# A change to a kernel

A Trainium2 kernel in raw Bass. Each change is traced through the code before it is run; then its result is given, and at the end why.

## The inputs

The reference program's inputs, by name, type and shape:

~~~text
x: float32 [3125, 256]
src: int32 [100000]
dst: int32 [100000]
edge_attr_32: float32 [100000, 32]
edge_type_3: int32 [100000]
L0_gnn_W_layer: float32 [256, 256]
L0_gnn_b_layer: float32 [256]
L0_gnn_w_a1: float32 [1, 256]
L0_gnn_b_a1: float32 [1]
L0_gnn_w_a2: float32 [1, 256]
L0_gnn_b_a2: float32 [1]
L0_ffn_attention_mask: float32 [8, 1, 1, 256]
L0_ffn_wr: float32 [256, 1]
L0_ffn_br: float32 [1]
L0_ffn_w1: float32 [256, 1024]
L0_ffn_b1: float32 [1024]
L0_ffn_w2: float32 [1024, 256]
L0_ffn_b2: float32 [256]
L1_gnn_weights: float32 [3, 3, 256, 256]
L1_gnn_roots: float32 [3, 256, 256]
L1_gnn_biases: float32 [3, 256]
L1_gnn_edge_w: float32 [32, 256]
L1_gnn_edge_b: float32 [256]
L1_ffn_Wr: float32 [256, 8]
L1_ffn_br: float32 [8]
L1_ffn_W1: float32 [8, 256, 512]
L1_ffn_b1: float32 [8, 512]
L1_ffn_W2: float32 [8, 512, 256]
L1_ffn_b2: float32 [8, 256]
L1_ffn_gamma: float32 [256]
L1_ffn_beta: float32 [256]
~~~

## The kernel

This version passes the check below. Parts that the changes do not touch are left out, as marked.

~~~python
import math
from contextlib import ExitStack
import concourse.bass as bass
from concourse import mybir
FP32 = mybir.dt.float32
BF16 = mybir.dt.bfloat16
FP16 = mybir.dt.float16
INT32 = mybir.dt.int32
ALU = mybir.AluOpType
ACT = mybir.ActivationFunctionType
X_AXIS = mybir.AxisListType.X
ds = bass.ds
P = 128
N = 3125
D = 256
# ... lines 16 to 19 left out
EP, EC = 125, 800
R = 3
F_ATTR = 32
LAYERS = 3
# ... lines 24 to 27 left out
BKT_A, BKT_B = NT, R * NT
def slots_tiles(buckets):
    return -(-((E + buckets * (P - 1)) // P) // 8) * 8
TA, TB = slots_tiles(BKT_A), slots_tiles(BKT_B)
QB = TB // 4
TURN = 8
# ... lines 34 to 36 left out
assert TB // 4 % TURN == 6
assert TA // 4 == EC // 4 + 2
W_SRC, W_SEG = 32, 33
RW = 34
MID = N // 2
HC = D + 2
AC = D + 1
def build(nc, t, out):
    ctx = ExitStack()
    with ctx:
# ... lines 47 to 49 left out
        def S(name):
            if name not in sems:
                sems[name] = ctx.enter_context(nc.semaphore(name))
            return sems[name]
        def turns(h):
            return (TB // 4 - h + TURN - 1) // TURN
# ... lines 56 to 59 left out
        def landed_before(l, h):
            return (64 * turns_G(h) if h < 5 else 0) + l * 64 * ((TB // 4 - h + XG - 1) // XG)
# ... lines 62 to 64 left out
        def kept_before(l, h):
            return l * 16 * ((TB // 4 - h + EW - 1) // EW)
# ... lines 67 to 70 left out
        class Steps:
            def __init__(self, eng, name):
                self.eng, self.name, self.n = eng, name, 0
            def did(self, ins):
                ins.then_inc(S(self.name), 1)
                self.n += 1
            def settle(self):
                self.eng.wait_ge(S(self.name), self.n)
            def run(self, ins):
                self.did(ins)
                self.settle()
# ... lines 82 to 86 left out
        x_mem = sb("x_mem", [P, NT * D])
        x_sb = x_mem.rearrange("p (t d) -> p t d", d=D)
# ... lines 89 to 92 left out
        acc_mem = sb("acc_mem", [P, (BKT_B + 1) * AC])
        acc = acc_mem.rearrange("p (w c) -> p w c", c=AC)
        sort_mem = sb("sort_mem", [P, 7 * EC])
        keyA, keyB = (sort_mem[:EP, k * EC // 2:(k + 1) * EC // 2].bitcast(BF16) for k in range(2))
        dstm, segp = (sort_mem[:EP, (1 + k) * EC:(2 + k) * EC] for k in range(2))
        itemB = sort_mem[:EP, 3 * EC:5 * EC].rearrange("p (c e) -> p c e", c=2)
        tileA = sort_mem[:EP, 5 * EC:6 * EC]
        addrB = sort_mem[:, 6 * EC:7 * EC].bitcast(INT32)
        winpA, winpB = sb("winpA", [1, TA // 4], INT32), sb("winpB", [1, TB // 4], INT32)
# ... lines 102 to 117 left out
        raw = [acc_mem[:EP, k * EC:(k + 1) * EC].bitcast(INT32) for k in range(5)]
        src_i, dst_i, rel_i, hi_i, lo_i = raw
        o = 5 * EC
        cnt = acc_mem[:, o:o + EC]; o += EC
        cum = acc_mem[:, o:o + EC]; o += EC
        zeros = acc_mem[:, o:o + EC]; o += EC
        base_sb = acc_mem[:, o:o + 8 * BKT_B]; o += 8 * BKT_B
        base_r = acc_mem[:, o:o + 8 * BKT_B]; o += 8 * BKT_B
        base_p = [acc_mem[:, o + k * 4 * BKT_B:o + (k + 1) * 4 * BKT_B].bitcast(BF16) for k in range(3)]; o += 12 * BKT_B
        slotf = acc_mem[:EP, o:o + EC]; o += EC
        loA = acc_mem[:EP, o:o + EC // 2].bitcast(FP16); o += EC // 2
        iotaT = acc_mem[:, o:o + TB]; o += TB
        iota_h = acc_mem[:, o:o + TA // 2].bitcast(FP16); o += TA // 2
        winge = acc_mem[:, o:o + TB]; o += TB
        winbc = acc_mem[:, o:o + TB]; o += TB
        fill = acc_mem[:, o:o + 8 * RW]; o += 8 * RW
        kring = acc_mem[:, o:o + 4 * 192].bitcast(BF16).rearrange("p (k c) -> p k c", k=4); o += 4 * 192
        prod = [acc_mem[:EP, o + k * 384:o + (k + 1) * 384] for k in range(2)]; o += 2 * 384
        slotg = acc_mem[:EP, o:o + 40]; o += 40
        pick = acc_mem[:EP, o:o + 80].bitcast(BF16); o += 80
        lone = acc_mem[:EP, o:o + 2 * 256].bitcast(FP16).rearrange("p (h k s) -> p h k s", h=2, k=4); o += 2 * 256
        lput = acc_mem[:EP, o:o + 2 * 512].bitcast(FP16).rearrange("p (h k v s) -> p h k v s", h=2, k=4, v=2); o += 2 * 512
        acc_end = (BKT_B + 1) * AC
# ... lines 141 to 144 left out
        erec_mem = xnt_mem[:EP, o:o + 40 * RW]; o += 40 * RW
# ... lines 146 to 149 left out
        slot_i, row_i = (xnt_mem[:EP, o + k * 20:o + (k + 1) * 20].bitcast(INT32) for k in range(2)); o += 40
# ... lines 151 to 168 left out
        gidx = z(3136, 20, INT32).rearrange("p (h k) -> p h k", h=5)
# ... lines 170 to 173 left out
        o = (BKT_A + 1) * AC
        ta1 = acc_mem[:, o:o + TA]; o += TA
        tm = acc_mem[:, o:o + TA]; o += TA
        tx = acc_mem[:, o:o + TA]; o += TA
        ty = acc_mem[:, o:o + TA]; o += TA
        pay = acc_mem[:, o:o + 20 * HC].rearrange("p (h k c) -> p h k c", h=5, k=4); o += 20 * HC
        assert o <= acc_end
        stB = sort_mem[:, 0:80 * RW].rearrange("p (u c w) -> p u c w", u=4, c=20)
        stB_i = sort_mem[:, 80 * RW:80 * RW + 80].bitcast(INT32).rearrange("p (u c) -> p u c", u=4)
        assert 80 * RW + 80 <= 6 * EC
        a1 = small[:, 330:355]
        a2 = small[:, 355:380]
        gmin = small[:, 430:432]
        stats = small[:, 64:214].rearrange("p (t c) -> p t c", c=6)
        mv = small[:, 214:264].rearrange("p (t c) -> p t c", c=2)
        sd = small[:, 264:289]
        rs = small[:, 289:314]
        w_row = acc_mem[:, 0:NP_]
        o = NP_
        w1_sb = acc_mem[:, o:o + 2 * HID].rearrange("p (k f) -> p k f", k=2); o += 2 * HID
        w2_sb = acc_mem[:, o:o + 8 * D].rearrange("p (j d) -> p j d", d=D); o += 8 * D
        hid_sb = acc_mem[:, o:o + 2 * 8 * 512].rearrange("p (h j n) -> p h j n", h=2, j=8); o += 2 * 8 * 512
        seen = acc_mem[:, o:o + NP_ // 2].bitcast(BF16); o += NP_ // 2
        ycol = acc_mem[:, o:o + 2 * D].rearrange("p (h d) -> p h d", h=2); o += 2 * D
        assert o <= acc_end
        xt = xt_mem[:, 0:2 * NP_].rearrange("p (k n) -> p k n", k=2)
        tok_w = small[:, 330:355]
        n_gt = small[:, 355:430].rearrange("p (c t) -> p c t", c=3)
        coef = small[:, 432:457]
        real = small[:, 457:458]
        b1_sb = small[:, 460:468]
        br_sb = small[:, 468:469]
        low = z(0, P)
        w_turn = z(P, P)
        lw = xt_mem[:, 0:LAYERS * 8 * D].rearrange("p (l m d) -> p l m d", l=LAYERS, m=8)
        rec_mem = [x_mem[:, 16 * D + k * 4 * RW:16 * D + (k + 1) * 4 * RW] for k in range(TURN)]
        rec, reci = ([(m_ if dt == FP32 else m_.bitcast(dt)).rearrange("p (k w) -> p k w", k=4) for m_ in rec_mem]
                     for dt in (FP32, INT32))
        at = z(512, 256).rearrange("p (h n) -> p h n", h=2)
        oneh = z(1024, 1024).rearrange("p (h k s) -> p h k s", h=2, k=4)
        msg = z(2048, 8 * AC).rearrange("p (h k c) -> p h k c", h=2, k=4)
        we = z(4240, D)
        wb = z(4496, 128, BF16)
        one16 = z(4624, 64, BF16)
        be_f = z(4688, D)
# ... lines 219 to 225 stand in the diff
        ew = [x_mem[:, k * 4 * D:(k + 1) * 4 * D].rearrange("p (k d) -> p k d", k=4) for k in range(EW)]
        turned = sort_mem[:, 0:8 * D].rearrange("p (h n) -> p h n", h=2)
        flat = sort_mem[:, 8 * D:16 * D].rearrange("p (h m d) -> p h m d", h=2, m=4)
        inv = small[:, 320:395]
        biased = z(5000, D)
        gate = small[:, 0:64]
        wr_sb = small[:, 470:486].rearrange("p (k e) -> p k e", k=2)
        recB_d = dram("recB_d", [P * TB, RW])
        edge_d = dram("edge_d", [EP, EC * RW])
        h_d = dram("h_d", [NP_, HC])
        pay_d = dram("pay_d", [P, TA * HC])
        x_d = dram("x_d", [NP_, D])
        ew_d = dram("ew_d", [P, TB * D])
        x2_d = dram("x2_d", [NP_, D])
        tok_d = dram("tok_d", [1, NP_])
        baseB_d, baseA_d = dram("baseB_d", [3, EC * BKT_B], BF16), dram("baseA_d", [3, EC * BKT_A], BF16)
        SORT_B = dict(nb=BKT_B, T=TB, cols=5, bodies=EC // 20, key=keyB, base_d=baseB_d, winp=winpB, n=0)
        SORT_A = dict(nb=BKT_A, T=TA, cols=10, bodies=EC // 40, key=keyA, base_d=baseA_d, winp=winpA, n=1)
        GROUPS_B, GROUPS_A = EC // 5, EC // 10
        BODIES = EC // 20
        def hot(s, k, q):
            width = s["cols"] * s["nb"]
            return held[:, ds(q * width, width)] if s["n"] else kring[:, k, :width]
        def hot_late(k):
            return kringL[:, k, :5 * BKT_B]
        block = ctx.enter_context(nc.Block())
        @block.sync
        def _(sp):
            for dst, name in ((src_i, "src"), (dst_i, "dst"), (rel_i, "edge_type_3")):
                sp.dma_start(dst, t[name].rearrange("(p c) -> p c", c=EC)).then_inc(S("ids_loaded"), 16)
            x_rows = t["x"][0:(NT - 1) * P, :].rearrange("(t p) d -> p t d", p=P)
            sp.wait_ge(S("x_zeroed"), 1)
            sp.dma_start(x_sb[:, 0:NT - 1, :], x_rows).then_inc(S("x_loaded"), 16)
            sp.dma_start(x_sb[0:LAST, NT - 1, :], t["x"][(NT - 1) * P:N, :]).then_inc(S("x_loaded"), 16)
            sp.dma_start(wl, t["W_layer_t"].rearrange("(k p) d -> p k d", p=P)).then_inc(S("att_w_loaded"), 16)
            for k, name in enumerate(("L0_gnn_b_layer", "L0_gnn_w_a1", "L0_gnn_w_a2")):
                sp.dma_start(vecs[:, k, :], t[name].rearrange("(a d) -> a d", a=1).broadcast_to([P, D]))\
                    .then_inc(S("att_w_loaded"), 16)
            for k, name in enumerate(("L0_gnn_b_a1", "L0_gnn_b_a2")):
# ... lines 265 to 268 left out
            for q in range(0, TB // 8, 27):
                n = min(27, TB // 8 - q)
                sp.dma_start(rows8[:, q:q + n, :], fill.rearrange("p (a c) -> p a c", a=1).broadcast_to([P, n, 8 * RW]))\
# ... lines 272 to 276 left out
                    h, turn = j % 5, 2 * i + j // 5
                    sp.wait_ge(S(f"landed{h}"), turn * 64 + 64)
                    sp.dma_start(pay_d[:, ds((10 * i + j) * 4 * HC, 4 * HC)],
                                 pay[:, h, :, :].rearrange("p k c -> p (k c)")).then_inc(S(f"kept{h}"), 16)
            looped(sp, TA // 40, keep)
            keep(TA // 40, TA // 4 % 10)
            sp.wait_ge(S("addr_ready"), BODIES)
            for u in range(2):
                sp.wait_ge(S(f"edges_stored{u}"), BODIES // 2 * 16)
            def stage_edges(n):
                for u in range(4):
                    if due(n * 320):
                        sp.wait_ge(S(f"edges_put{u}"), n * 320)
                        sp.sem_inc(S("passed"), 1)
                    i = 4 * n + u
                    sp.dma_start(stB[:EP, u, :, :].rearrange("p c w -> p (c w)"),
                                 edge_d[:, ds(i * 20 * RW, 20 * RW)]).then_inc(S(f"fed{4 + u}"), 16)
                    sp.dma_start(stB_i[:EP, u, :], addrB[:EP, ds(i * 20, 20)]).then_inc(S(f"fed{4 + u}"), 16)
            looped(sp, BODIES // 4, stage_edges)
            for k in range(4):
                sp.dma_start(we[32 * k:32 * k + 32, :], t["L1_gnn_edge_w"]).then_inc(S("edge_w_loaded"), 16)
            sp.dma_start(be_f, t["L1_gnn_edge_b"].rearrange("(a d) -> a d", a=1).broadcast_to([P, D]))\
                .then_inc(S("edge_w_loaded"), 16)
            sp.wait_ge(S("x2_ready"), 1)
            sp.dma_start(x2_d.rearrange("(t p) d -> p t d", p=P), x_sb).then_inc(S("x2_moved"), 16)
            for l in range(LAYERS):
                for r in range(R):
                    sp.dma_start(lw[:, l, 2 * r:2 * r + 2, :], t["L1_gnn_weights"][l, r].rearrange("(k p) d -> p k d", p=P))\
                        .then_inc(S("layer_w_loaded"), 16)
                sp.dma_start(lw[:, l, 6:8, :], t["L1_gnn_roots"][l].rearrange("(k p) d -> p k d", p=P))\
                    .then_inc(S("layer_w_loaded"), 16)
            sp.dma_start(vecs[:, 0:LAYERS, :], t["L1_gnn_biases"].rearrange("(a l) d -> a l d", a=1).broadcast_to([P, LAYERS, D]))\
                .then_inc(S("layer_w_loaded"), 16)
            recs = recB_d.rearrange("(p t) w -> p (t w)", p=P)
            for l in range(LAYERS):
                for t0 in range(0, NT, 5):
                    if l:
                        sp.wait_ge(S("updated"), (l - 1) * NT + t0 + 5)
                    else:
                        sp.wait_ge(S("state_ready"), t0 // 5 + 1)
# ... lines 317 to 323 stand in the diff
                    if Q >= TURN:
                        if l == 0:
                            sp.wait_ge(S("attr_packed"), Q - TURN + 1)
                        x_ = (Q - TURN) % XG
                        sp.wait_ge(S(f"landed{x_}"), landed_before(l, x_) + (Q - TURN) // XG * 64 + 64)
                        sp.wait_ge(S("seg_ready"), l * QB + Q - TURN + 1)
                    sp.dma_start(rec[h].rearrange("p k w -> p (k w)"),
                                 recs[:, Q * 4 * RW:(Q + 1) * 4 * RW]).then_inc(S(f"fed{h}"), 16)
                def store_ew(Q):
                    sp.wait_ge(S("ew_copied"), 2 * Q + 2)
                    sp.dma_start(ew_d[:, Q * 4 * D:(Q + 1) * 4 * D], ew[Q % EW].rearrange("p k d -> p (k d)"))\
                        .then_inc(S(f"ew_moved{Q % EW}"), 16)
                def load_ew(Q):
                    if Q < EW:
                        sp.wait_ge(S(f"ew_moved{Q}"), kept_before(l, Q))
                    sp.wait_ge(S("multiplied"), l * 2 * QB + max(0, 2 * Q - 2 * EW + 2))
                    sp.dma_start(ew[Q % EW].rearrange("p k d -> p (k d)"), ew_d[:, Q * 4 * D:(Q + 1) * 4 * D])\
                        .then_inc(S(f"ew_moved{Q % EW}"), 16)
                lag = LAG if l == 0 else EW
                for Q in range(QB + lag):
                    if Q < QB:
                        feed(Q)
                    if Q >= lag and l == 0:
                        store_ew(Q - lag)
                    elif Q >= lag:
                        load_ew(Q - lag)
            sp.wait_ge(S("multiplied"), LAYERS * 2 * QB)
            sp.wait_ge(S("seg_ready"), LAYERS * QB)
            sp.wait_ge(S("rec_turned"), QB)
            sp.dma_start(x_sb, x2_d.rearrange("(t p) d -> p t d", p=P)).then_inc(S("x2_moved"), 16)
            sp.wait_ge(S("x3_ready"), 1)
            sp.dma_start(wr_sb, t["L1_ffn_Wr"].rearrange("(k p) e -> p k e", p=P)).then_inc(S("gate_w_loaded"), 16)
            sp.dma_start(gate[0:1, 0:8], t["L1_ffn_br"].rearrange("(a e) -> a e", a=1)).then_inc(S("gate_w_loaded"), 16)
            for k, name in ((2, "L1_ffn_gamma"), (3, "L1_ffn_beta")):
                sp.dma_start(vecs[:, k, :], t[name].rearrange("(a d) -> a d", a=1).broadcast_to([P, D]))\
                    .then_inc(S("norm_w_loaded"), 16)
            sp.wait_ge(S("chosen"), 1)
            for c in range(2):
                e = sp.value_load(gate[0:1, 62 + c:63 + c].bitcast(INT32), min_val=0, max_val=NE - 1)
                sp.dma_start(w1_sb[:, :, c * FE:(c + 1) * FE],
                             t["L1_ffn_W1"][ds(e, 1), :, :].rearrange("e (k p) f -> p (e k) f", p=P)).then_inc(S("moe_w_loaded"), 16)
                sp.dma_start(w2_sb[:, 4 * c:4 * c + 4, :],
                             t["L1_ffn_W2"][ds(e, 1), :, :].rearrange("e (j p) d -> p (e j) d", p=P)).then_inc(S("moe_w_loaded"), 16)
                sp.dma_start(b1_sb[:, 4 * c:4 * c + 4],
                             t["b1_moe"][ds(e, 1), :, :].rearrange("e p j -> p (e j)")).then_inc(S("moe_w_loaded"), 16)
                sp.dma_start(vecs[:, c, :], t["L1_ffn_b2"][ds(e, 1), :].broadcast_to([P, D])).then_inc(S("moe_w_loaded"), 16)
            for t0 in range(0, NT, 5):
                sp.wait_ge(S("out_ready"), t0 // 5 + 1)
                if t0 + 5 < NT:
                    sp.dma_start(out[t0 * P:(t0 + 5) * P, :].rearrange("(t p) d -> p t d", p=P), x_sb[:, t0:t0 + 5, :])\
                        .then_inc(S("out_stored"), 16)
            sp.dma_start(out[(NT - 5) * P:(NT - 1) * P, :].rearrange("(t p) d -> p t d", p=P), x_sb[:, NT - 5:NT - 1, :])\
                .then_inc(S("out_stored"), 16)
            sp.dma_start(out[(NT - 1) * P:N, :], x_sb[0:LAST, NT - 1, :]).then_inc(S("out_stored"), 16)
            sp.wait_ge(S("out_stored"), 96)
            sp.wait_ge(S("x_loaded"), 32)
            sp.wait_ge(S("layer_w_loaded"), 16 * 13)
        @block.gpsimd
        def _(pool):
            g = nc.gpsimd
            g.memset(x_sb[:, NT - 1, :], 0.0).then_inc(S("x_zeroed"), 1)
            g.memset(fill, 0.0).then_inc(S("p_const"), 1)
            g.iota(iota, pattern=[[1, P]], base=0, channel_multiplier=0,
                   allow_small_or_imprecise_dtypes=True).then_inc(S("p_const"), 1)
            g.iota(iota_b, pattern=[[1, P]], base=0, channel_multiplier=0,
                   allow_small_or_imprecise_dtypes=True).then_inc(S("p_const"), 1)
            g.iota(iota_col, pattern=[[1, 1]], base=0, channel_multiplier=1,
                   allow_small_or_imprecise_dtypes=True).then_inc(S("p_const"), 1)
            g.iota(iotaT, pattern=[[1, TB]], base=0, channel_multiplier=0,
                   allow_small_or_imprecise_dtypes=True).then_inc(S("p_const"), 1)
            g.memset(ones, 1.0).then_inc(S("p_const"), 1)
            g.memset(ones_b, 1.0).then_inc(S("p_const"), 1)
            g.memset(zeros, 0.0).then_inc(S("p_const"), 1)
            g.memset(pick, 0.0).then_inc(S("p_const"), 1)
            g.memset(tri_b, 1.0).then_inc(S("p_const"), 1)
            pool.wait_ge(S("p_const"), 10)
            g.memset(pick[:, 79:80], 1.0).then_inc(S("p_const"), 1)
            g.memset(fill.rearrange("p (t c) -> p t c", c=RW)[:, :, W_SEG:W_SEG + 1], -1.0).then_inc(S("p_const"), 1)
            pool.wait_ge(S("p_const"), 12)
            pool.sem_inc(S("fill_ready"), 1)
            def gather_h(i, quads=10):
                for j in range(quads):
                    h, turn, Q = j % 5, 2 * i + j // 5, 10 * i + j
                    if due(turn * 16):
                        pool.wait_ge(S(f"kept{h}"), turn * 16)
                    if due(Q - 4):
                        pool.wait_ge(S("a2_kept"), Q - 4)
                    pool.wait_ge(S("gidx_staged"), Q + 1)
                    pool.sem_inc(S("passed_pool"), 1)
                    for k in range(4):
                        pool.indirect_dma_start(
                            out=pay[:, h, k, :], out_offset=None, in_=h_d,
                            in_offset=bass.IndirectOffsetOnAxis(ap=gidx[:, h, k:k + 1], axis=0))\
                            .then_inc(S(f"landed{h}"), 16)
            pool.wait_ge(S("h_stored"), 16)
            looped(pool, TA // 40, gather_h)
            gather_h(TA // 40, TA // 4 % 10)
            def scatter_edges(n):
                for u in range(4):
                    pool.wait_ge(S(f"fed{4 + u}"), n * 32 + 32)
                    pool.sem_inc(S("passed_pool"), 1)
                    for k in range(20):
                        pool.indirect_dma_start(
                            out=recB_d, out_offset=bass.IndirectOffsetOnAxis(ap=stB_i[:EP, u, k:k + 1], axis=0),
                            in_=stB[:EP, u, k, :], in_offset=None).then_inc(S(f"edges_put{u}"), 16)
            pool.wait_ge(S("filled"), 16 * (-(-(TB // 8) // 27)))
# ... lines 430 to 439 stand in the diff
                pool.wait_ge(S("state_stored"), l * 80 + 80)
                pool.wait_ge(S("x2_moved"), 16)
                def gather_x(i, quads=TURN):
                    for h in range(quads):
                        Q = TURN * i + h
                        pool.wait_ge(S(f"fed{h}"), fed_before(l, h) + i * 16 + 16)
                        if due(2 * Q - 2 * XG + 2):
                            pool.wait_ge(S("multiplied"), l * 2 * QB + 2 * Q - 2 * XG + 2)
                        pool.sem_inc(S("passed_pool"), 1)
                        for k in range(4):
                            pool.indirect_dma_start(
                                out=xg[h % XG][:, k, :], out_offset=None, in_=x_d,
                                in_offset=bass.IndirectOffsetOnAxis(ap=reci[h][:, k, W_SRC:W_SRC + 1], axis=0))\
                                .then_inc(S(f"landed{h % XG}"), 16)
                looped(pool, TB // 4 // TURN, gather_x)
                gather_x(TB // 4 // TURN, TB // 4 % TURN)
        @block.scalar
        def _(act):
            a = nc.scalar
            attr = t["edge_attr_32"].rearrange("(p e) f -> p (e f)", e=EC)
            def sqrt_of_var(n):
                if due(n):
                    act.wait_ge(S("var_ready"), n)
                a.activation(sd, sd, ACT.Sqrt).then_inc(S("std_ready"), 1)
            def load_attr(i, h):
                if due(i - 1):
                    act.wait_ge(S("attr_hi"), 3 * i - 3)
                    if not isinstance(i, int):
                        act.sem_inc(S("passed"), 1)
                act.dma_start(attr_in[:, h, :, :].rearrange("p c f -> p (c f)"),
                              attr[:, ds(i * 640, 640)]).then_inc(S(f"attr_loaded{h}"), 16)
            def store_base(s):
                nb = s["nb"]
                act.wait_ge(S("base_ready"), s["n"] + 1)
                for k in range(3):
                    act.dma_start(s["base_d"][k, :].rearrange("(k j b) -> j k b", j=100, b=nb),
                                  base_p[k][:100, :8 * nb].rearrange("j (k b) -> j k b", b=nb)).then_inc(S("base_stored"), 16)
                act.wait_ge(S("base_stored"), s["n"] * 48 + 48)
            def load_rows(i, h):
                if due(4 * i + 2 * h - 2):
# ... lines 480 to 482 left out
            def make_records(i, h, n):
# ... lines 484 to 487 left out
                a.activation(erec[:, h, :, W_SRC].bitcast(INT32), itemB[:, 0, ds(i * 20, 20)].bitcast(INT32), ACT.Copy)\
                    .then_inc(S("attr_hi"), 1)
                a.activation(erec[:, h, :, W_SEG], itemB[:, 1, ds(i * 20, 20)], ACT.Copy).then_inc(S("attr_hi"), 1)
            def store_edges(i, h):
# ... lines 492 to 494 left out
                act.dma_start(edge_d[:, ds(i * 20 * RW, 20 * RW)],
# ... lines 496 to 524 left out
            def gather_side(n):
                for u in range(2):
                    i = 2 * n + u
                    first, last = isinstance(i, int) and i == 0, isinstance(i, int) and i == BODIES - 1
# ... lines 529 to 546 left out
            looped(act, BODIES // 2, gather_side)
            stage_quad(5 * BODIES, 0, BODIES)
            stage_quad(5 * BODIES + 1, 1, BODIES)
            store_edges(BODIES - 1, 1)
# ... lines 551 to 556 left out
            def weigh(Q, h, n):
# ... lines 558 to 561 left out
                for k in range(4):
                    a.activation(pay[:, h, k, :AC], pay[:, h, k, :AC], ACT.Copy, scale=amv[:, h % 2, 16 + k:17 + k])\
# ... lines 564 to 618 left out
            for u in range(2):
                act.wait_ge(S(f"edges_stored{u}"), BODIES // 2 * 16)
# ... lines 621 to 629 left out
            for l in range(LAYERS):
# ... lines 631 to 655 left out
                def first_layer(i, quads=TURN):
                    for h in range(quads):
                        Q = TURN * i + h
                        relu(Q, h)
                        if quads == TURN or h + 2 < quads:
                            copy_ew(Q + 2, h + 2, i * (TURN // EW) + (h + 2) // EW)
                        if quads == TURN or h + 4 < quads:
                            copy_attr(Q + 4, h + 4)
                        if quads == TURN or h + 5 < quads:
                            pack_attr(Q + 5, (h + 5) % TURN, i + (h + 5) // TURN)
                def later_layer(i, quads=TURN):
                    for h in range(quads):
                        relu(TURN * i + h, h)
                if l == 0:
# ... lines 670 to 676 left out
                    looped(act, TB // 4 // TURN, first_layer)
                    first_layer(TB // 4 // TURN, TB // 4 % TURN)
                else:
                    looped(act, TB // 4 // TURN, later_layer)
                    later_layer(TB // 4 // TURN, TB // 4 % TURN)
                act.wait_ge(S("inv_ready"), l + 1)
                act.wait_ge(S("flushed_b"), l * TB + TB)
                a_flat = lambda tt, h: [
                    a.activation(flat[:, h, r, :], acc_mem[:, ds((tt + r * NT) * AC, D)], ACT.Copy,
# ... lines 686 to 708 left out
        def _(pe):
# ... lines 710 to 833 left out
            looped(pe, BODIES // 2, gather_side)
            turn_v(5 * BODIES, 0)
            turn_v(5 * BODIES + 1, 1)
# ... lines 837 to 851 left out
            def sum_rows(Q, h):
                for k in range(4):
# ... lines 854 to 856 left out
                    m.matmul(bank[3 + k][:, :AC], seg1[:, h, k, :], pay[:, h, k, :AC], start=True, stop=True)\
# ... lines 858 to 916 left out
            for l in range(LAYERS):
                if l == 0:
                    pe.wait_ge(S("edge_w_ready"), 1)
# ... lines 920 to 938 left out
                def sums(Q):
                    pe.wait_ge(S("seg_ready"), l * QB + Q + 1)
                    for k in range(4):
# ... lines 942 to 944 left out
                        if tile >= 3:
                            pe.wait_ge(S("flushed_b"), l * TB + tile - 2)
                        m.matmul(bank[5 + tile % 3][:, :AC], oneh[:, Q % 2, k, :], msg[:, Q % 2, k, :], start=True, stop=True)\
# ... lines 948 to 964 left out
                pe.wait_ge(S("flushed_b"), l * TB + TB)
# ... lines 966 to 1005 left out
        def _(dve):
# ... lines 1007 to 1009 left out
            st.did(v.tensor_scalar(ident, iota, iota_col, None, ALU.is_equal))
            st.did(v.tensor_scalar(ident_b, iota, iota_col, None, ALU.is_equal))
            st.did(v.tensor_scalar(tri, iota, iota_col, None, ALU.is_gt))
            st.did(v.tensor_copy(iota_h, iotaT[:, :TA]))
            v.tensor_scalar(tri_b[:EP, :], iota[:EP, :], iota_col[:EP], None, ALU.is_gt).then_inc(S("const_ready"), 1)
            dve.wait_ge(S("ids_loaded"), 48)
            v.tensor_single_scalar(hi_i, src_i, 7, ALU.logical_shift_right).then_inc(S("dve_step"), 1); st.n += 1
            v.tensor_single_scalar(lo_i, src_i, 127, ALU.bitwise_and).then_inc(S("dve_step"), 1); st.n += 1
            st.did(v.tensor_copy(itemB[:, 0, :].bitcast(INT32), src_i))
            st.did(v.tensor_scalar(dstm, dst_i, float(-MID), None, ALU.add))
            st.settle()
            st.did(v.tensor_copy(keyA, hi_i))
            st.did(v.tensor_scalar(segp, lo_i, 1.0, None, ALU.add))
            st.settle()
            st.did(v.tensor_single_scalar(hi_i, dst_i, 7, ALU.logical_shift_right))
            st.did(v.tensor_single_scalar(lo_i, dst_i, 127, ALU.bitwise_and))
            st.settle()
            st.did(v.scalar_tensor_tensor(keyB, rel_i, float(NT), hi_i, ALU.mult, ALU.add))
            st.did(v.tensor_copy(itemB[:, 1, :], lo_i))
            st.settle()
            dve.sem_inc(S("items_ready"), 1)
            def count(s):
# ... lines 1032 to 1050 left out
                for b in range(2):
                    dve.wait_ge(S("counts_turned"), n_ * 2 + b + 1)
                    st.did(v.tensor_copy(cnt[:nb, b * half:(b + 1) * half].rearrange("p (g c) -> p c g", c=cols),
# ... lines 1054 to 1057 left out
                ti = small[:nb, 2:3].bitcast(INT32)
                st.run(v.tensor_scalar(ti, cum[:nb, EC - 1:EC], 127.0, None, ALU.add))
                st.run(v.tensor_single_scalar(small[:nb, 3:4].bitcast(INT32), ti, 7, ALU.logical_shift_right))
                v.tensor_copy(small[:nb, 1:2], small[:nb, 3:4].bitcast(INT32)).then_inc(S("tiles_ready"), 1)
                dve.wait_ge(S("tilesum"), n_ + 1)
                dve.wait_ge(S("tiles_ready"), n_ + 1)
                st.did(v.tensor_scalar(small[:nb, 4:5], bank[2][:nb, 0:1], 128.0, None, ALU.mult))
# ... lines 1065 to 1068 left out
                if n_:
                    st.run(v.tensor_copy(small[:nb, 6:7], bank[2][:nb, 0:1]))
                    dve.wait_ge(S("winge_ready"), n_ + 1)
                    st.did(v.scalar_tensor_tensor(winhot[:nb, :], iotaT[:nb, :T], small[:nb, 6:7], winge[:nb, :T],
# ... lines 1073 to 1075 left out
                if n1 < 8 * nb:
                    st.did(v.tensor_copy(base_sb[:100, n1:8 * nb], bank[4][:100, n1 - 450:8 * nb - 450]))
# ... lines 1078 to 1088 left out
                st.did(v.tensor_scalar(w[:, :512], bank[5][:, :], float(nb), None, ALU.min))
                st.run(v.tensor_scalar(w[:, 512:T], bank[6][:, :T - 512], float(nb), None, ALU.min))
                four = w[0:1, :T].rearrange("p (a b) -> p a b", b=4)
                upper = winge[0:1, :T // 4].bitcast(INT32)
                st.did(v.scalar_tensor_tensor(s["winp"], four[:, :, 1], 128.0, four[:, :, 0], ALU.mult, ALU.add))
                st.run(v.scalar_tensor_tensor(upper, four[:, :, 3], 128.0, four[:, :, 2], ALU.mult, ALU.add))
                st.run(v.tensor_single_scalar(upper, upper, 14, ALU.logical_shift_left))
                st.run(v.tensor_tensor(s["winp"], s["winp"], upper, ALU.bitwise_or))
            def rank_A(i):
                for k in range(4):
                    q = i * 4 + k
                    dve.wait_ge(S("ranked"), q + 1)
                    v.tensor_tensor(prod[k % 2][:, :10 * BKT_A], bank[k % 2][:EP, :10 * BKT_A],
                                    hot(SORT_A, k, q)[:EP], ALU.mult).then_inc(S("rank_masked"), 1)
# ... lines 1103 to 1109 left out
            def split_slots():
                st.run(v.tensor_copy(hi_i, slotf))
                st.run(v.tensor_single_scalar(lo_i, hi_i, 127, ALU.bitwise_and))
                st.run(v.tensor_single_scalar(hi_i, hi_i, 7, ALU.logical_shift_right))
                st.did(v.tensor_copy(loA, lo_i))
# ... lines 1115 to 1121 left out
            def late_group(i, k):
                q = i * 4 + k
                dve.wait_ge(S("ranked"), GROUPS_A + q + 1)
                v.tensor_tensor(prodL[k % 2][:, :5 * BKT_B], bank[2 + k % 2][:EP, :5 * BKT_B],
                                hot_late(k)[:EP], ALU.mult).then_inc(S("rank_masked"), 1)
# ... lines 1127 to 1130 left out
            def late_address(i):
# ... lines 1132 to 1135 left out
                v.tensor_single_scalar(row_i, slot_i, 127, ALU.bitwise_and).then_inc(S("slots_kept"), 1)
                v.tensor_single_scalar(slot_i, slot_i, 7, ALU.logical_shift_right).then_inc(S("slots_kept"), 1)
                dve.wait_ge(S("slots_kept"), kept + i * 3 + 3)
                v.scalar_tensor_tensor(addrB[:EP, ds(i * 20, 20)], row_i, float(TB), slot_i, ALU.mult, ALU.add)\
                    .then_inc(S("addr_ready"), 1)
                dve.wait_ge(S("addr_ready"), i + 1)
            def norm_stats(src, tt):
                st.run(v.bn_stats(stats[:, tt, :], src[:, tt, :]))
                st.did(v.bn_aggr(mv[:, tt, :], stats[:, tt, :]))
            def layer_norm(n, dst, done, src=x_sb, stats_made=False, group=NT, then=None):
                if not stats_made:
                    for tt in range(NT):
                        st.did(v.bn_stats(stats[:, tt, :], src[:, tt, :]))
                    st.settle()
                    for tt in range(NT):
                        st.did(v.bn_aggr(mv[:, tt, :], stats[:, tt, :]))
# ... lines 1152 to 1156 left out
                for t0 in range(0, NT, group):
                    for tt in range(t0, t0 + group):
                        st.did(v.tensor_scalar(dst[:, tt, :], src[:, tt, :], mv[:, tt, 0:1], rs[:, tt:tt + 1],
                                               ALU.subtract, ALU.mult))
# ... lines 1161 to 1171 left out
            st.did(v.memset(htab[:, :, D:D + 1], 1.0))
# ... lines 1173 to 1184 left out
            for c, dst in ((1, a1), (2, a2)):
                for t0 in range(0, NT, 5):
                    vb = vecs[:, c:c + 1, :].broadcast_to([P, 5, D])
                    st.run(v.tensor_tensor(dots, htab[:, t0:t0 + 5, :D], vb, ALU.mult))
                    st.run(v.tensor_reduce(dst[:, t0:t0 + 5], dots, X_AXIS, ALU.add))
            st.did(v.tensor_scalar(a1, a1, small[:, 320:321], None, ALU.add))
# ... lines 1191 to 1198 left out
            st.did(v.tensor_scalar(a1, a1, gmin[:, 1:2], None, ALU.subtract))
# ... lines 1200 to 1204 left out
            st.run(v.tensor_scalar(winA, winbc[:, :TA], float(BKT_A - 1), None, ALU.min))
# ... lines 1206 to 1219 left out
            for c, add in ((0, float(MID)), (1, -1.0)):
# ... lines 1221 to 1230 left out
            st.did(v.memset(tx[:, 0:1], 0.0))
            st.did(v.memset(ty[:, TA - 1:], 0.0))
            st.did(v.tensor_tensor(tx[:, 1:], winA[:, 1:], winA[:, :TA - 1], ALU.is_equal))
            st.did(v.tensor_tensor(ty[:, :TA - 1], winA[:, 1:], winA[:, :TA - 1], ALU.is_equal))
            st.run(v.memset(acc_mem[:, :(BKT_A + 1) * AC], 0.0))
# ... lines 1236 to 1242 left out
            def select(Q, h, g_, turn):
# ... lines 1244 to 1247 left out
                for k in range(4):
                    last = v.tensor_scalar(vsel[:, h, k, :], iota, gseg[:, g_, k:k + 1], pay[:, g_, k, HC - 1:HC],
                                           ALU.is_equal, ALU.mult)
# ... lines 1251 to 1268 left out
            looped(dve, BODIES // 2, gather_side)
            select(5 * BODIES, 0, 0, BODIES)
            select(5 * BODIES + 1, 1, 1, BODIES)
# ... lines 1272 to 1274 left out
            st.run(v.tensor_tensor_scan(tm, tx, vmax, 0.0, ALU.mult, ALU.max))
            st.run(v.tensor_tensor_scan(vmax[:, ::-1], ty[:, ::-1], tm[:, ::-1], 0.0, ALU.mult, ALU.max))
            st.run(v.tensor_tensor(tx, vmax, ta1, ALU.add))
            st.run(v.scalar_tensor_tensor(tm, tx, 0.01, tx, ALU.mult, ALU.max))
# ... lines 1279 to 1284 left out
            def windows(Q, winp, base):
                packed = dve.value_load(winp[0:1, ds(Q, 1)])
                return [nc.s_assert_within((packed >> (7 * k)) & 127 if k else packed & 127, 0, base - 1,
                                           skip_runtime_bounds_check_because="the windows are clamped to the spare one as they are packed") * AC
                        for k in range(4)]
            def offsets(Q):
                return nc.values_load_multi_w_load_instructions(
                    winB[0:1, 4 * Q:4 * Q + 4], [mybir.EngineType.DVE], min_val=0, max_val=BKT_B * AC,
                    skip_runtime_bounds_check_because="the windows are clamped to the spare one as they are packed")[1]
            def flush(Q, k, wins, bank_, summed, flushed, off):
# ... lines 1295 to 1298 left out
                a_ = acc_mem[:, ds(wins[k], AC)]
                v.tensor_tensor(a_, a_, bank_[:, :AC], ALU.add).then_inc(flushed, 1)
# ... lines 1301 to 1316 left out
            def logit_leak(Q, h):
                dve.wait_ge(S("lin_step"), Q * 2 + 1)
                v.scalar_tensor_tensor(amv[:, h, 8:12], amv[:, h, 8:12], 0.01, amv[:, h, 8:12], ALU.mult, ALU.max)\
# ... lines 1320 to 1364 left out
            for tt in range(NT):
                st.did(v.scalar_tensor_tensor(x_sb[:, tt, :], acc[:, tt, :D], rs[:, tt:tt + 1], x_sb[:, tt, :],
                                              ALU.mult, ALU.add))
# ... lines 1368 to 1377 left out
            for t0 in range(0, NT, 5):
                st.run(v.tensor_tensor(dots, xn[:, t0:t0 + 5, :], vecs[:, 0:1, :].broadcast_to([P, 5, D]), ALU.mult))
                st.run(v.tensor_reduce(tok_w[:, t0:t0 + 5], dots, X_AXIS, ALU.add))
            st.did(v.tensor_scalar(real, iota_col, float(LAST), None, ALU.is_lt))
            st.did(v.tensor_scalar(low, iota, iota_col, None, ALU.is_lt))
            st.run(v.tensor_scalar(tok_w, tok_w, br_sb, None, ALU.add))
            st.run(v.tensor_scalar(tok_w[:, NT - 1:], tok_w[:, NT - 1:], real, None, ALU.mult))
            st.run(v.tensor_scalar(coef[:, 0:1], real, -1.0, 3.0e38, ALU.add, ALU.mult))
            st.run(v.tensor_tensor(tok_w[:, NT - 1:], tok_w[:, NT - 1:], coef[:, 0:1], ALU.add))
            dve.sem_inc(S("router_ready"), 1)
            dve.wait_ge(S("router_pe"), 1)
            st.run(v.tensor_copy(w_turn[:NT, :], bank[7][:NT, :P]))
            dve.sem_inc(S("router_turned"), 1)
            dve.wait_ge(S("router_row"), 16)
            st.run(v.memset(n_gt, 0.0))
            for tt in range(NT):
                w_ = tok_w[:, tt:tt + 1]
                for c, (lo_, n_, op) in enumerate(((0, tt * P, ALU.is_ge), (tt * P, NP_ - tt * P, ALU.is_gt))):
                    if n_:
                        st.run(v.scalar_tensor_tensor(seen[:, :n_], w_row[:, lo_:lo_ + n_], w_, ones[:, 0:1].broadcast_to([P, n_]),
                                                      op, ALU.mult, accum_out=n_gt[:, c, tt:tt + 1]))
                st.run(v.scalar_tensor_tensor(seen[:, :P], w_row[:, tt * P:(tt + 1) * P], w_, low, ALU.is_equal, ALU.mult,
                                              accum_out=n_gt[:, 2, tt:tt + 1]))
                cf = coef[:, tt:tt + 1]
                st.run(v.tensor_tensor(cf, n_gt[:, 0, tt:tt + 1], n_gt[:, 1, tt:tt + 1], ALU.add))
                st.run(v.tensor_tensor(cf, cf, n_gt[:, 2, tt:tt + 1], ALU.add))
                st.run(v.scalar_tensor_tensor(cf, cf, float(TOPK), w_, ALU.is_lt, ALU.mult))
                y = token_tile(0, tt)
                st.run(v.scalar_tensor_tensor(y, y, cf, xn[:, tt, :], ALU.mult, ALU.add))
                st.run(v.tensor_tensor(x_sb[:, tt, :], x_sb[:, tt, :], y, ALU.add))
                norm_stats(x_sb, tt)
            st.settle()
            dve.sem_inc(S("x2_ready"), 1)
            dve.wait_ge(S("edge_w_loaded"), 80)
            st.did(v.memset(one16, 1.0))
            st.run(v.tensor_copy(wb, be_f))
            st.run(v.tensor_tensor(be_r, be_f, wb, ALU.subtract))
            st.run(v.tensor_copy(be_p[0], be_r))
            st.run(v.tensor_tensor(be_p[1], be_r, be_p[0], ALU.subtract))
            row = small[:, 0:1].bitcast(INT32)
            st.run(v.tensor_copy(row, iota_col))
            st.run(v.tensor_single_scalar(row, row, 31, ALU.bitwise_and))
            st.run(v.tensor_copy(small[:, 1:2], row))
            for c in range(3):
                st.run(v.tensor_scalar(small[:, 2 + c:3 + c], small[:, 1:2], float(c), None, ALU.is_equal))
            st.run(v.tensor_scalar(wb, wb, small[:, 2:3], None, ALU.mult))
# ... lines 1424 to 1436 stand in the diff
                    st.did(v.memset(acc_mem[:, 38 * AC:], 0.0))
                    dve.wait_ge(S("acc_half"), l - 1 + 1)
                    st.settle()
                def flush_B(Q, k, wins):
                    flush(Q, k, wins, bank[5 + (4 * Q + k) % 3], S("summed"), S("flushed_b"), l * TB)
                def compare(Q):
                    h = Q % TURN
                    dve.wait_ge(S(f"fed{h}"), fed_before(l, h) + Q // TURN * 16 + 16)
                    v.tensor_tensor(oneh[:, Q % 2, :, :], iota.rearrange("p (a s) -> p a s", a=1).broadcast_to([P, 4, P]),
                                    rec[h][:, :, W_SEG:W_SEG + 1].broadcast_to([P, 4, P]), ALU.is_equal)\
                        .then_inc(S("seg_ready"), 1)
                def multiply(Q, j):
                    h = Q % XG
                    if j == 0:
                        dve.wait_ge(S(f"landed{h}"), landed_before(l, h) + Q // XG * 64 + 64)
                        if Q > 1:
                            dve.wait_ge(S("summed"), l * TB + 4 * Q - 4)
                        if l == 0:
                            dve.wait_ge(S("ew_copied"), 2 * Q + 2)
                        else:
                            dve.wait_ge(S(f"ew_moved{h}"), kept_before(l, h) + Q // EW * 16 + 16)
                    v.tensor_tensor(msg[:, Q % 2, 2 * j:2 * j + 2, :D], ew[h][:, 2 * j:2 * j + 2, :],
                                    xg[h][:, 2 * j:2 * j + 2, :], ALU.mult).then_inc(S("multiplied"), 1)
                for Q in range(QB):
                    multiply(Q, 0)
                    multiply(Q, 1)
                    if Q:
                        wins = offsets(Q - 1)
                        flush_B(Q - 1, 0, wins)
                        flush_B(Q - 1, 1, wins)
                    compare(Q)
                    if Q:
                        flush_B(Q - 1, 2, wins)
                        flush_B(Q - 1, 3, wins)
                wins = offsets(QB - 1)
                for k in range(4):
                    flush_B(QB - 1, k, wins)
                dve.wait_ge(S("flushed_b"), l * TB + TB)
                if l == 0:
                    st.run(v.tensor_scalar(inv, acc[:, 0:BKT_B, D], 1.0, None, ALU.max))
# ... lines 1477 to 1492 left out
                def finish(tt):
                    if tt == 0:
                        dve.wait_ge(S("x2_moved"), 32)
                    dve.wait_ge(S("updated"), l * NT + tt + 1)
                    if tt == NT - 1:
                        st.run(v.tensor_scalar(xn[:, tt, :], xn[:, tt, :], real, None, ALU.mult))
                    st.run(v.tensor_tensor(x_sb[:, tt, :], x_sb[:, tt, :], xn[:, tt, :], ALU.add))
                    norm_stats(x_sb, tt)
                if l == LAYERS - 1:
# ... lines 1502 to 1529 left out
            st.run(v.tensor_scalar(small[:, 490:492], small[:, 490:492], 1.0 / N, None, ALU.mult))
# ... lines 1531 to 1534 left out
            def softmax(dst, n):
# ... lines 1536 to 1542 left out
                st.run(v.tensor_scalar(dst, dst, G(60, 61), None, ALU.mult))
            st.run(v.tensor_tensor(G(8, 16), bank[6][0:1, 0:8], G(0, 8), ALU.add))
            softmax(G(8, 16), 1)
            capacity = float(math.ceil(N * 1.25 / NE))
            st.run(v.tensor_scalar(G(16, 24), G(8, 16), float(N), 1e-30, ALU.mult, ALU.max))
            st.run(v.reciprocal(G(16, 24), G(16, 24)))
            st.run(v.tensor_scalar(G(16, 24), G(16, 24), capacity, 1.0, ALU.mult, ALU.min))
            st.run(v.tensor_tensor(G(24, 32), G(8, 16), G(16, 24), ALU.mult))
            softmax(G(24, 32), 2)
            for c in range(2):
                st.run(v.tensor_reduce(G(48 + c, 49 + c), G(24, 32), X_AXIS, ALU.max))
                st.run(v.tensor_scalar(G(32, 40), G(24, 32), G(48 + c, 49 + c), -100.0, ALU.is_equal, ALU.mult))
# ... lines 1555 to 1557 left out
                st.run(v.tensor_scalar(G(32, 40), row8, G(50 + c, 51 + c), -10.0, ALU.is_equal, ALU.mult))
                st.run(v.tensor_tensor(G(24, 32), G(24, 32), G(32, 40), ALU.add))
            st.run(v.tensor_copy(G(62, 64).bitcast(INT32), G(50, 52)))
# ... lines 1561 to 1566 left out
            st.run(v.tensor_tensor(G(57, 58), G(40, 41), G(56, 57), ALU.mult))
# ... lines 1568 to 1571 left out
            for c in range(2):
                st.did(v.tensor_scalar(w2_sb[:, 4 * c:4 * c + 4, :], w2_sb[:, 4 * c:4 * c + 4, :], small[:, 494 + c:495 + c],
                                       None, ALU.mult))
            st.run(v.tensor_scalar(vecs[:, 0, :], vecs[:, 0, :], small[:, 494:495], None, ALU.mult))
            st.run(v.scalar_tensor_tensor(vecs[:, 1, :], vecs[:, 1, :], small[:, 495:496], vecs[:, 0, :], ALU.mult, ALU.add))
# ... lines 1577 to 1583 left out
            def scaled(t0):
                xx = xn[:, t0:t0 + 5, :]
                st.run(v.tensor_tensor(xx, xx, vecs[:, 2:3, :].broadcast_to([P, 5, D]), ALU.mult))
# ... lines 1587 to 1613 left out
~~~

## The check

Each version is built for the chip and then run in the instruction-level simulator with its race detector on. The run must end, and the outputs must be finite and agree with the reference within bounds. A version can fail by a data race, a semaphore race, a deadlock, NaN or inf, wrong values, a read of memory that it has not written, or a refusal by the build. The simulator fills memory that was never written with NaN and refuses most reads of bytes that still belong to an earlier tile.

## Change 1, to the kernel above

~~~diff
--- before.py
+++ after.py
@@ -219,7 +219,7 @@
         be_r = z(768, D)
         attc = z(768, 256).rearrange("p (h n) -> p h n", h=2)
         be_p = [z(256 + 128 * k, 128, BF16) for k in range(2)]
-        winB = sort_mem[0:1, 16 * D:16 * D + TB].bitcast(INT32)
+        winB = x_mem[0:1, 16 * D + TURN * 4 * RW:16 * D + TURN * 4 * RW + TB].bitcast(INT32)
         winB4 = winB.rearrange("p (a b) -> p a b", b=4)
         xg = [m_[:, k * 4 * D:(k + 1) * 4 * D].rearrange("p (k d) -> p k d", k=4)
               for m_ in (sort_mem,) for k in range(XG)]
@@ -317,7 +317,8 @@
                     sp.dma_start(x_d[t0 * P:(t0 + 5) * P, :].rearrange("(t p) d -> p t d", p=P), xn[:, t0:t0 + 5, :])\
                         .then_inc(S("state_stored"), 16)
                 if l == 0:
-                    sp.wait_ge(S("edge_w_ready"), 1)
+                    for u in range(4):
+                        sp.wait_ge(S(f"edges_put{u}"), BODIES // 4 * 320)
                     sp.wait_ge(S("x2_moved"), 16)
                 def feed(Q):
                     h = Q % TURN
@@ -430,10 +431,8 @@
             looped(pool, BODIES // 4, scatter_edges)
             for l in range(LAYERS):
                 if l == 0:
-                    pool.wait_ge(S("x2_ready"), 1)
                     for u in range(4):
                         pool.wait_ge(S(f"edges_put{u}"), BODIES // 4 * 320)
-                    g.memset(acc_mem, 0.0).then_inc(S("acc_zeroed"), 1)
                 if l:
                     pool.wait_ge(S("flat_ready"), (l - 1) * NT + NT)
                     g.memset(acc_mem[:, 0:38 * AC], 0.0).then_inc(S("acc_half"), 1)
@@ -1424,13 +1423,14 @@
             for c in range(2):
                 st.run(v.scalar_tensor_tensor(wb, be_p[c], small[:, 3 + c:4 + c], wb, ALU.mult, ALU.add))
             st.did(v.memset(msg[:, :, :, D:AC], 1.0))
-            dve.wait_ge(S("acc_zeroed"), 1)
-            for k in range(4):
-                st.run(v.tensor_scalar(winB4[:, :, k], winpB, 7 * k, 127, ALU.logical_shift_right, ALU.bitwise_and))
-            st.did(v.tensor_scalar(winB, winB, float(AC), None, ALU.mult))
             st.settle()
             dve.sem_inc(S("edge_w_ready"), 1)
             layer_norm(3, xn, "state_ready", stats_made=True, group=5)
+            st.did(v.memset(acc_mem, 0.0))
+            dve.wait_ge(S("x2_moved"), 16)
+            for k in range(4):
+                st.run(v.tensor_scalar(winB4[:, :, k], winpB, 7 * k, 127, ALU.logical_shift_right, ALU.bitwise_and))
+            st.run(v.tensor_scalar(winB, winB, float(AC), None, ALU.mult))
             for l in range(LAYERS):
                 if l:
                     dve.wait_ge(S("flat_ready"), (l - 1) * NT + NT)
~~~

### Trace

1. Hunks in order.
 - `winB` moves from `sort_mem[0:1, 16*D:...]` to `x_mem[0:1, 16*D + TURN*4*RW:...]`.
 - On sp, the `edge_w_ready` wait becomes four `edges_put{u}` waits at `BODIES // 4 * 320`.
 - Pool loses its `x2_ready` wait and its `acc_mem` memset with `acc_zeroed`.
 - DVE loses the `acc_zeroed` wait. It zeroes `acc_mem` itself after `layer_norm(3, ...)`, then waits `x2_moved` 16 and unpacks `winB`.

2. Sizes. E = 100000 and BKT_B = 75, so `slots_tiles` gives TB = 856 and QB = 214 (214 % 8 = 6, as asserted). `x_mem` has 25*256 = 6400 columns. `ew` ends at or before 16*D = 4096 and `rec` fills 4096..5183 (8*4*34 = 1088), so `winB` is 5184..6039 on partition 0. It fits beside `rec`, and those columns belong to `x_sb` tiles 20 to 23.

3. Is `x_sb` still needed when `winB` is first written? The store `sp.dma_start(x2_d..., x_sb)` increments `x2_moved`, and DVE waits for 16 before unpacking. `layer_norm` reads `x_sb` earlier on the same engine and calls `st.settle()` after each group, a wait that covers those reads. The first writes are safe. Each unpack is `st.run`, and the last multiply is too, so the first `offsets` load follows settled data.

4. Does sp's new wait keep `rec` and `recB_d` ordered? Before feeding, sp passes `state_ready` 1 to 5, so the layer-norm groups that read `x_sb` are done, and `edge_w_ready` was incremented before them. The scatters end at `edges_put{u}` = 10*320 = 3200, waited directly. `x2_moved` 16 covers the store's reads. This hunk holds.

5. Is the DVE memset of `acc_mem` safe without Pool's chain? DVE has passed the router and the `x2_ready` increment, which was Pool's own condition. `fill` also lies in `acc_mem`. DVE's `edge_w_loaded` 80 needs DMAs issued after `stage_edges`, whose trip n = 9 waits `edges_put` 2880; those scatters follow Pool's `filled` wait. The memset is `st.did`, so it is counted in `st.n` and the following `st.run` waits past it before any flush.

6. Pool's dropped `x2_ready`: before `gather_x` it waits `state_stored` 80 and `x2_moved` 16, both of which lie after `x2_ready`, and it keeps the `edges_put` waits guarding `sort_mem` for `xg`. Printed lines show no remaining waiter for `acc_zeroed`; the omitted ACT and PE lines cannot be checked for one.

7. Deadlock? DVE waits `x2_moved` 16 after issuing `x2_ready` and all layer-norm groups. sp needs only `x2_ready` to start that store, and its later `state_ready` waits are fed by the preceding layer norm. No cycle appears.

8. When do the `winB` bytes die? DVE reads them by `offsets(Q)`, i.e. `values_load_multi_w_load_instructions(winB[0:1, 4*Q:4*Q + 4], ...)`, in all three layers.
 - First trip: Q = 0 reads nothing; Q = 1 reads entries 0..3.
 - Middle: Q = 100 reads entries 396..399.
 - Last in the loop: Q = 213 runs `multiply(213, 0)` and `multiply(213, 1)`, then `offsets(212)`, then two flushes, then `compare(213)`, then two more flushes.
 - After the loop comes `wins = offsets(QB - 1)`, reading entries 852..855, columns 6036..6039.

9. Who overwrites those columns? sp ends the layers with `wait_ge(S("multiplied"), LAYERS * 2 * QB)` = 1284, `wait_ge(S("seg_ready"), LAYERS * QB)` = 642, `wait_ge(S("rec_turned"), QB)`, then `sp.dma_start(x_sb, x2_d...)`. That DMA writes all of `x_sb`, columns 6036..6039 of partition 0 included.

10. Is the last load ordered before that DMA? In layer 2, `multiplied` reaches 1284 at `multiply(213, 1)` and `seg_ready` reaches 642 at `compare(213)`. Both precede `offsets(213)` in DVE order, and `rec_turned` counts only to QB, the first layer's turns. Between `compare(213)` and the load stand `flush_B(212, 2)` and `flush_B(212, 3)`, whose sums come from PE, so the load may come well after sp is released. No sp wait covers `flushed_b`, `updated` for layer 2, or anything after the load. `finish` waits `x2_moved` 32, but that only holds DVE's later reads of `x_sb`.

11. In the old layout `winB` lay in `sort_mem`, outside this DMA's destination, so the three waits sufficed. Now the DMA write and the DVE register load of the same 16 bytes are unordered. If the DMA won, float bits would become accumulator offsets.

12. Weighing: step 10 is a missing order on every schedule, and the other places closed on printed lines. The forecast is a reported data race between the reload of `x_sb` and the last `offsets(QB - 1)` load; wrong values or a bad address would be only a timing-dependent consequence.

Verdict before the run: it fails with a data race (chance of passing: 6 in 100).

### Result

The version failed with a data race.

~~~text
RaceCondition: Single-core race (core 0)
READ(x_mem) without proper synchronization with prior op WRITE(x_mem) that updates x2_moved to 32, but this READ only waited on x2_moved >= 16. The prior op is SDMA packets on HWDGE queue of SP (qSPDynamicHW) engines 0,1,2,3,4,5,6,7,8,9,10,11,12,13,14,15 (#1616 on engine 0).
Prior Instruction I-3776 :  SP DMACopy wait:S[rec_turned]>=214 out=[dt.float32@x_mem_set:[[6400, 128], [256, 25], [1, 256]]] in=[dt.float32@x2_d_set:[[256, 128], [32768, 25], [1, 256]]] queue=qSPDynamicHW mode=Copy oob_is_err=True cce_op=AluOpType.bypass single_packet=False ant_dge_precooked=True  update:S[x2_moved]+=16
Current Instruction I-53155 : DVE TensorLoad out=[R[DVE_tmp_load_x_mem_53151], R[DVE_tmp_load_x_mem_53152], R[DVE_tmp_load_x_mem_53153], R[DVE_tmp_load_x_mem_53154]] in=[dt.int32@x_mem_set+6036:[[6400, 1], [1, 4]]] 
~~~

## Trying a fix

Step 10 found it: the READ at x_mem+6036 is DVE's `offsets(QB - 1)` load, and the WRITE taking `x2_moved` to 32 is sp's `x_sb` reload. Moving `winB` set it off. The reload must wait for a DVE count made after that load; `flushed_b` has one.

~~~diff
--- before.py
+++ after.py
@@ -351,4 +351,5 @@
             sp.wait_ge(S("multiplied"), LAYERS * 2 * QB)
             sp.wait_ge(S("seg_ready"), LAYERS * QB)
+            sp.wait_ge(S("flushed_b"), LAYERS * TB)
             sp.wait_ge(S("rec_turned"), QB)
             sp.dma_start(x_sb, x2_d.rearrange("(t p) d -> p t d", p=P)).then_inc(S("x2_moved"), 16)
~~~

`flushed_b` reaches LAYERS * TB = 3 * 856 = 2568 only with the last flush, whose address registers come from the racing load, so every read of `winB` precedes the reload. DVE itself waits for the same total in the last layer, so it is reachable. Those flushes need PE's sums and nothing further from sp, so no cycle is visible. What remains is a fault in the tail that the stop hid, though the change leaves that code alone. Chance of passing: 92 in 100.

The patched version passed the check.

The patched version, which was not run on a chip, confirms in the simulator that waiting for the last layer's flushes removes the reported race, and shows no second fault in the tail. It does not prove each hunk of the change alone. The wait cures the fault and keeps the whole change. It gives up only the overlap of the reload with the last flushes.

## Why change 1 failed

What decides the case is that a semaphore count protects a buffer only if it is reached after the buffer's last read; being late in the same loop is not enough. The last flushes address `acc_mem` with `wins`, so their increments follow that load. Before the change, `winB` lay in `sort_mem`, outside the reload's destination.

A chip would be at risk too: the Trainium skill's architecture page calls unsynchronised concurrent access to the same memory a real hazard. If the reload wins, x2 bits become accumulator offsets (not run).

The trace in hindsight. The forecast was right. Steps 8 to 10 decided it and hold: step 8 finds the last load, step 9 the write over its bytes, and step 10 the missing order. Some steps rest on unprinted lines: step 2 takes E and EW from left-out definitions, and step 10 takes the meaning of `rec_turned` from unseen increments, though the message shows that its wait for 214 did not order the pair. The patched version, which adds only one wait, settles for the simulator what steps 6 and 7 could not read from left-out lines: a leftover `acc_zeroed` waiter and a deadlock. The trace named no second fault, and the patched version showed none.

To carry over. When a buffer moves into memory that a later DMA refills, find the buffer's last reader, including a load after the loop, and check that at least one wait before the DMA can be met only after that read, directly or through a chain of waits, and not merely late in the same loop.
